# A change to a kernel

A Trainium2 kernel in Tile for eight cores. Each change is traced through the code before it is run; then its result is given, and at the end why.

## The inputs

From the reference program:

~~~python
kernel_name = 'mk_decoder_preln_d1_seqx_r8_6ad89b'
~~~

The reference program's inputs, by name, type and shape, before any split over the cores:

~~~text
x: bfloat16 [16, 128, 256]
ctx_2048: bfloat16 [16, 128, 256]
L0_attn_q_a_w: bfloat16 [256, 192]
L0_attn_q_a_ln_w: bfloat16 [192]
L0_attn_q_b_w: bfloat16 [192, 6144]
L0_attn_kv_a_w: bfloat16 [256, 128]
L0_attn_kv_a_ln_w: bfloat16 [64]
L0_attn_kv_b_w: bfloat16 [64, 8192]
L0_attn_o_w: bfloat16 [4096, 256]
L0_xattn_time_decay: bfloat16 [256]
L0_xattn_time_first: bfloat16 [256]
L0_ffn_Wr: bfloat16 [256, 8]
L0_ffn_Wg: bfloat16 [8, 256, 176]
L0_ffn_Wu: bfloat16 [8, 256, 176]
L0_ffn_Wd: bfloat16 [8, 176, 256]
L0_ffn_Sg: bfloat16 [256, 704]
L0_ffn_Su: bfloat16 [256, 704]
L0_ffn_Sd: bfloat16 [704, 256]
L0_ffn_Wsg: bfloat16 [256, 1]
~~~

## The kernel

This version passes the check below.

~~~python
import numpy as np
import ml_dtypes
from concourse import mybir
import concourse.bass as bass
F32 = mybir.dt.float32
BF16 = mybir.dt.bfloat16
ACT = mybir.ActivationFunctionType
ALU = mybir.AluOpType
AX = mybir.AxisListType
GROUPS = [list(range(8))]
NEG = -1.0e30
A8 = ("core_a", "core_b", "hbm")
def input_shard_spec():
    return {
        "x": (A8, None, None),
        "ctx_2048": (A8, None, None),
        "L0_attn_q_b_w": (None, A8),
        "L0_attn_kv_b_w": (None, A8),
        "L0_attn_o_w": (A8, None),
    }
def _tables():
    t = np.arange(128, dtype=np.float64)
    inv = 1.0 / 10000.0 ** (np.arange(0, 64, 2, dtype=np.float64) / 64)
    ang = t[:, None] * inv[None, :]
    cos, sin = np.cos(ang), np.sin(ang)
    f32 = np.concatenate([np.eye(128), cos, cos, -sin, sin], axis=1).astype(np.float32)
    bf = np.concatenate([np.eye(128), np.tile(cos.T, (4, 1)), np.tile(sin.T, (4, 1))], axis=1)
    sel = np.zeros((9, 17 * 128))
    for f in range(1408):
        sel[f // 176, f] = 0.5
    sel[8, 1408:2112] = 0.5
    return f32, bf.astype(ml_dtypes.bfloat16), sel.astype(ml_dtypes.bfloat16)
def kernel(tc, ins, outs):
    nc = tc.nc
    out = outs[0]
    g = lambda n: ins["L0_" + n][tuple(slice(None) for _ in ins["L0_" + n].shape)]
    tabf_np, tabb_np, sel_np = _tables()
    tabf_d = nc.inline_tensor(tabf_np, name="tabf")
    tabb_d = nc.inline_tensor(tabb_np, name="tabb")
    sel_d = nc.inline_tensor(sel_np, name="seltab")
    with (
        tc.sbuf_pool(name="w", bufs=1) as W,
        tc.sbuf_pool(name="s1", bufs=1) as S1,
        tc.sbuf_pool(name="s2", bufs=2) as S2,
        tc.sbuf_pool(name="s3", bufs=3) as S3,
        tc.sbuf_pool(name="s4", bufs=4) as S4,
        tc.psum_pool(name="psc", bufs=4) as PSC,
        tc.psum_pool(name="ppt", bufs=1) as PPT,
        tc.psum_pool(name="ppo", bufs=1) as PPO,
        tc.psum_pool(name="pmm", bufs=2) as PMM,
    ):
        def mmt(shape, dt=F32):
            return PMM.tile(shape, dt, tag="mm", name="mm")
        def sct(shape, dt=F32):
            return PSC.tile(shape, dt, tag="sc", name="sc")
        allR = W.tile([128, 8, 2, 4, 64], BF16, name="allR")
        allL = W.tile([128, 8, 2, 4, 64], BF16, name="allL")
        allV = W.tile([128, 8, 2, 256], BF16, name="allV")
        qaT = W.tile([128, 2, 2, 128], BF16, name="qaT")
        nc.vector.memset(allR[96:128], 0.0)
        nc.gpsimd.memset(allL[96:128, 0:4], 0.0)
        nc.vector.memset(allL[96:128, 4:8], 0.0)
        nc.vector.memset(qaT[96:128], 0.0)
        mhalf = W.tile([128, 4], F32, name="mhalf")
        nc.gpsimd.memset(mhalf[:], -0.5)
        one4 = W.tile([128, 4], F32, name="one4")
        nc.gpsimd.memset(one4[:], 1.0)
        warm_ = W.tile([128, 4], F32, name="warmpow")
        nc.gpsimd.tensor_tensor(out=warm_[:], in0=one4[:], in1=mhalf[:], op=ALU.pow)
        with tc.block(schedule_with_timeline_sim=True):
            qb = W.tile([96, 2, 768], BF16, name="qb")
            kvb = W.tile([64, 4, 256], BF16, name="kvb")
            ow = W.tile([128, 4, 256], BF16, name="ow")
            tabb = W.tile([128, 384], BF16, name="tabb")
            tabf = W.tile([128, 256], F32, name="tabf")
            xs = W.tile([128, 2, 256], BF16, name="xs")
            wa = W.tile([128, 2, 320], BF16, name="wa")
            nc.sync.dma_start(out=xs[:], in_=ins["x"][:, :, :].rearrange("b t c -> t b c"))
            nc.scalar.dma_start(out=tabb[:], in_=tabb_d[:, :])
            nc.sync.dma_start(out=qb[:], in_=g("attn_q_b_w").rearrange("(k p) n -> p k n", p=96))
            nc.scalar.dma_start(out=kvb[:], in_=g("attn_kv_b_w").rearrange("r (h n) -> r h n", h=4))
            nc.sync.dma_start(out=wa[:, :, 0:192], in_=g("attn_q_a_w").rearrange("(p k) n -> p k n", k=2))
            nc.scalar.dma_start(out=wa[:, :, 192:320], in_=g("attn_kv_a_w").rearrange("(p k) n -> p k n", k=2))
            nc.scalar.dma_start(out=ow[:], in_=g("attn_o_w").rearrange("(h p) n -> p h n", p=128))
            nc.sync.dma_start(out=tabf[:], in_=tabf_d[:, :])
            qln = W.tile([96, 2], BF16, name="qln")
            nc.sync.dma_start(out=qln[:], in_=g("attn_q_a_ln_w").rearrange("(k p) -> p k", p=96), allow_slow_non_contiguous=True)
            kln = W.tile([128, 64], BF16, name="kln")
            nc.sync.dma_start(out=kln[:], in_=g("attn_kv_a_ln_w").unsqueeze(0).to_broadcast([128, 64]))
            cx = W.tile([128, 2, 256], BF16, name="cx")
            nc.sync.dma_start(out=cx[:], in_=ins["ctx_2048"][:, :, :].rearrange("b t c -> t b c"))
            tdb = W.tile([128, 2, 2], BF16, name="tdb")
            nc.sync.dma_start(out=tdb[:, 0, :], in_=g("xattn_time_decay").rearrange("(p k) -> p k", k=2))
            nc.sync.dma_start(out=tdb[:, 1, :], in_=g("xattn_time_first").rearrange("(p k) -> p k", k=2))
            wr = W.tile([128, 2, 9], BF16, name="wr")
            nc.sync.dma_start(out=wr[:, :, 0:8], in_=g("ffn_Wr").rearrange("(p k) n -> p k n", k=2), allow_slow_non_contiguous=True)
            nc.sync.dma_start(out=wr[:, :, 8:9], in_=g("ffn_Wsg").rearrange("(p k) n -> p k n", k=2), allow_slow_non_contiguous=True)
            sel = W.tile([128, 17, 128], BF16, name="sel")
            wg = W.tile([128, 2, 2176], BF16, name="wg")
            wu = W.tile([128, 2, 2176], BF16, name="wu")
            wd = W.tile([128, 17, 256], BF16, name="wd")
            def load_ffn(after):
                ds = []
                for (dst, rt, sh) in ((wg, "ffn_Wg", "ffn_Sg"), (wu, "ffn_Wu", "ffn_Su")):
                    for k in range(2):
                        ds.append(nc.sync.dma_start(
                            out=dst[:, k, 0:1408].rearrange("p (e f) -> p e f", e=8),
                            in_=g(rt).rearrange("e (p k) f -> k p e f", k=2)[k],
                        ))
                    ds.append(nc.sync.dma_start(out=dst[:, :, 1408:2112], in_=g(sh).rearrange("(p k) f -> p k f", k=2)))
                ds.append(nc.sync.dma_start(out=wd[:, 0:11, :], in_=g("ffn_Wd").rearrange("e f n -> (e f) n").rearrange("(j p) n -> p j n", p=128)))
                ds.append(nc.sync.dma_start(out=wd[:, 11:16, :], in_=g("ffn_Sd")[0:640, :].rearrange("(j p) n -> p j n", p=128)))
                ds.append(nc.sync.dma_start(out=wd[0:64, 16, :], in_=g("ffn_Sd")[640:704, :]))
                for d in ds:
                    tc.add_manual_dep(d.ins, after.ins.name, mybir.DependencyInfo(mybir.DependencyClass.Sync, mybir.DependencyReason.DATA), reason="weights after the exchange")
            identb = tabb[:, 0:128]
            cosT = tabb[:, 128:256]
            sinT = tabb[:, 256:384]
            identf = tabf[:, 0:128]
            cosK = tabf[:, 128:192]
            sinK = tabf[:, 192:256]
            def after(inst, dep):
                tc.add_manual_dep(inst.ins, dep.ins.name, mybir.DependencyInfo(mybir.DependencyClass.NoSync, mybir.DependencyReason.DATA), reason="order")
            def rsq(dst, src, eps, n, nm):
                tmp = S1.tile([128, 4], F32, name="rsqtmp" + nm)
                nc.gpsimd.tensor_scalar(out=tmp[:, 0:n], in0=src, scalar1=eps, scalar2=None, op0=ALU.add)
                return nc.gpsimd.tensor_tensor(out=dst, in0=tmp[:, 0:n], in1=mhalf[:, 0:n], op=ALU.pow)
            def layernorm(src, dst, nm):
                st = S1.tile([128, 6], F32, name="st_" + nm)
                nc.vector.bn_stats(out=st[:], in_=src)
                mv = S1.tile([128, 2], F32, name="mv_" + nm)
                nc.vector.bn_aggr(out=mv[:], in_=st[:])
                rs = S1.tile([128, 1], F32, name="rs_" + nm)
                rsq(rs[:], mv[:, 1:2], 1e-5, 1, nm)
                nmr = S1.tile([128, 1], F32, name="nmr_" + nm)
                nc.gpsimd.tensor_scalar(out=nmr[:], in0=mv[:, 0:1], scalar1=rs[:], scalar2=-1.0, op0=ALU.mult, op1=ALU.mult)
                nc.scalar.activation(dst, src, ACT.Identity, scale=rs[:], bias=nmr[:])
            def warm(src, n):
                pw_ = PPO.tile([128, 256], F32, tag="po", name="po")
                for _ in range(n):
                    nc.tensor.matmul(pw_[:], lhsT=identb, rhs=src, start=True, stop=True)
            CK = W.tile([128, 2, 65], BF16, name="CK")
            nc.gpsimd.memset(CK[:, :, 64:65], 1.0)
            KT = W.tile([128, 2, 3, 128], BF16, name="KT")
            vT = W.tile([128, 2, 2, 128], F32, name="vT")
            qlnf = W.tile([96, 2], F32, name="qlnf")
            kd = W.tile([128, 2, 3, 2, 64], BF16, name="kdA")
            sc = W.tile([128, 2, 2], F32, name="sclA")
            ss = W.tile([128, 2, 2], F32, name="ssA")
            pqs = [None, None]
            def make_k(b):
                pq = pqs[b]
                r1 = S2.tile([128, 64], F32, name="r1")
                r2 = S2.tile([128, 64], F32, name="r2")
                rs = rsA[b][:]
                nc.vector.scalar_tensor_tensor(out=r1[:], in0=pq[:, 64:128], scalar=rs, in1=cosK, op0=ALU.mult, op1=ALU.mult)
                nc.vector.scalar_tensor_tensor(out=r2[:, 0:32], in0=pq[:, 96:128], scalar=rs, in1=sinK[:, 0:32], op0=ALU.mult, op1=ALU.mult)
                nc.vector.scalar_tensor_tensor(out=r2[:, 32:64], in0=pq[:, 64:96], scalar=rs, in1=sinK[:, 32:64], op0=ALU.mult, op1=ALU.mult)
                nc.vector.tensor_tensor(out=kd[:, b, 1, 0, :], in0=r1[:], in1=r2[:], op=ALU.add)
                nc.vector.tensor_copy(kd[:, b, 2, 0, 0:32], kd[:, b, 1, 0, 32:64])
                nc.vector.tensor_scalar(out=kd[:, b, 2, 0, 32:64], in0=kd[:, b, 1, 0, 0:32], scalar1=-1.0, scalar2=None, op0=ALU.mult)
                nc.vector.scalar_tensor_tensor(out=kd[:, b, 0, 0, :], in0=pq[:, 0:64], scalar=sc[:, b, 1:2], in1=kln[:], op0=ALU.mult, op1=ALU.mult)
                nc.vector.tensor_copy(kd[:, b, :, 1, :], kd[:, b, :, 0, :])
                cp = nc.gpsimd.tensor_copy(CK[:, b, 0:64], kd[:, b, 0, 0, :])
                pt = PPT.tile([128, 3, 128], BF16, tag="pt", name="pt")
                for j in range(3):
                    nc.tensor.transpose(pt[:, j, :], kd[:, b, j, :, :].rearrange("p a d -> p (a d)"), identb)
                return nc.vector.tensor_copy(KT[:, b, :, :], pt[:]), cp
            mineR = W.tile([96, 2, 4, 64], BF16, name="mineR")
            mineL = W.tile([96, 2, 4, 64], BF16, name="mineL")
            mineV = W.tile([128, 2, 256], BF16, name="mineV")
            qT = W.tile([128, 4, 2, 96], BF16, name="qT")
            kvT = W.tile([128, 2, 4, 64], BF16, name="kvT")
            qb4 = qb[:].rearrange("p k (h n) -> p k h n", h=4)
            xn = [W.tile([128, 256], BF16, name="xnA%d" % b) for b in range(2)]
            xnT = [W.tile([128, 2, 128], BF16, name="xnT%d" % b) for b in range(2)]
            stA = [W.tile([128, 6], F32, name="stA%d" % b) for b in range(2)]
            mvA = [W.tile([128, 2], F32, name="mvA%d" % b) for b in range(2)]
            rsA = [W.tile([128, 1], F32, name="rsA%d" % b) for b in range(2)]
            qa = [W.tile([128, 192], BF16, name="qaA%d" % b) for b in range(2)]
            def ln_stats(b):
                nc.vector.bn_stats(out=stA[b][:], in_=xs[:, b, :])
                nc.vector.bn_aggr(out=mvA[b][:], in_=stA[b][:])
            epsv = [W.tile([128, 1], F32, name="epsv%d" % b) for b in range(2)]
            kvf = W.tile([128, 128], F32, name="kvf")
            def center(b):
                nc.vector.tensor_scalar(out=xn[b][:], in0=xs[:, b, :], scalar1=mvA[b][:, 0:1], scalar2=None, op0=ALU.subtract)
            def scales(b):
                nc.gpsimd.tensor_scalar(out=epsv[b][:], in0=mvA[b][:, 1:2], scalar1=1e-6, scalar2=1e-11, op0=ALU.mult, op1=ALU.add)
                rsq(rsA[b][:], mvA[b][:, 1:2], 1e-5, 1, "A%d" % b)
            def x_transpose(b):
                pt = sct([128, 2, 128], BF16)
                for k in range(2):
                    nc.tensor.transpose(pt[:, k, :], xn[b][:, k::2], identb)
                nc.vector.tensor_copy(xnT[b][:], pt[:])
            def qkv(b):
                pq_ = sct([128, 320])
                for k in range(2):
                    nc.tensor.matmul(pq_[:], lhsT=xnT[b][:, k, :], rhs=wa[:, k, :], start=(k == 0), stop=(k == 1))
                return pq_
            def squares(b, pq_):
                junk = S2.tile([128, 192], BF16, name="junk")
                nc.scalar.activation(junk[:], pq_[:, 0:192], ACT.Square, scale=192.0 ** -0.5, accum_out=ss[:, b, 0:1])
                junk = S2.tile([128, 192], BF16, name="junk")
                nc.scalar.activation(junk[:, 0:64], pq_[:, 192:256], ACT.Square, scale=0.125, accum_out=ss[:, b, 1:2])
                rsq(sc[:, b, :], ss[:, b, :], epsv[b][:], 2, "B%d" % b)
            def q_scale(b, pq_):
                nc.scalar.activation(qa[b][:], pq_[:, 0:192], ACT.Copy, scale=sc[:, b, 0:1])
            def q_transpose(b):
                ptq = sct([96, 2, 128], BF16)
                for k in range(2):
                    nc.tensor.transpose(ptq[:, k, :], qa[b][:, 96 * k:96 * k + 96], identb)
                nc.scalar.activation(qaT[0:96, 0, b, :], ptq[:, 0, :], ACT.Copy, scale=qlnf[:, 0:1])
                return nc.vector.tensor_scalar(out=qaT[0:96, 1, b, :], in0=ptq[:, 1, :], scalar1=qlnf[:, 1:2], scalar2=None, op0=ALU.mult)
            EARLY = {mybir.EngineType.PE, mybir.EngineType.Activation, mybir.EngineType.DVE, mybir.EngineType.Pool}
            with tc.manual_schedule(engines=EARLY), tc.collective(replica_groups=GROUPS, shared_outs=[allR[0:96], allL[0:96], allV[:]], sems=3) as cc:
                sems = cc.sems
                def share(dst, src, p, sem):
                    return cc.remote_dma_broadcast_einops(
                        dst.rearrange("p r %s -> p r (%s)" % (p, p)), src[:].rearrange("p %s -> p (%s)" % (p, p)),
                        remote_sem=sem, repeat="R p f -> S p R f")
                ln_stats(0)
                nc.vector.tensor_copy(mineR[:], qb4[:, :, :, 128:192])
                center(0)
                psq = sct([128, 4, 2, 96], BF16)
                for h in range(4):
                    for k in range(2):
                        nc.tensor.transpose(psq[:, h, k, :], qb[:, k, h * 192:h * 192 + 128], identb[0:96, 0:96])
                iR = share(allR[0:96], mineR, "k h n", sems[0])
                x_transpose(0)
                scales(0)
                ln_stats(1)
                nc.vector.tensor_copy(qT[:], psq[:])
                psk = sct([128, 2, 4, 64], BF16)
                for h in range(4):
                    for v in range(2):
                        nc.tensor.transpose(psk[:, v, h, :], kvb[:, h, v * 128:v * 128 + 128], identb[0:64, 0:64])
                pq0 = qkv(0)
                nc.vector.tensor_copy(kvT[:], psk[:])
                squares(0, pq0)
                pw = mmt([96, 2, 4, 64])
                for h in range(4):
                    for k in range(2):
                        nc.tensor.matmul(pw[:, k, h, :], lhsT=qT[:, h, k, :], rhs=kvT[:, 0, h, :], start=True, stop=True)
                center(1)
                nc.vector.tensor_copy(mineL[:], pw[:])
                iL = share(allL[0:96], mineL, "k h n", sems[1])
                x_transpose(1)
                nc.vector.tensor_scalar(out=qlnf[:], in0=qln[:], scalar1=192.0 ** -0.5, scalar2=None, op0=ALU.mult)
                q_scale(0, pq0)
                pv = mmt([128, 2, 256])
                for h in range(4):
                    r0 = 64 * (h % 2)
                    nc.tensor.matmul(pv[r0:r0 + 64, h // 2, :], lhsT=kvT[:, 1, h, :], rhs=ow[:, h, :], start=True, stop=True)
                pq1 = qkv(1)
                q_transpose(0)
                nc.vector.tensor_copy(mineV[:], pv[:])
                iV = share(allV[:], mineV, "k n", sems[2])
                scales(1)
                squares(1, pq1)
                q_scale(1, pq1)
                nc.scalar.copy(kvf[:], pq1[:, 192:320])
                pqs[0] = pq0[:, 192:320]
                pqs[1] = kvf[:]
                for (dst, sem, inc) in zip((allR[0:96], allL[0:96], allV[:]), sems, (iR, iL, iV)):
                    cc.wait_inc(sem, inc, acquire=[dst])
            Qlat = W.tile([128, 2, 16, 128], BF16, name="Qlat")
            Qc = W.tile([128, 2, 16, 128], BF16, name="Qc")
            Qs = W.tile([128, 2, 16, 128], BF16, name="Qs")
            RC = W.tile([128, 2, 32], F32, name="RC")
            def proj(dst, src, b, gi):
                for i in range(4):
                    R, hp = 2 * gi + i // 2, i % 2
                    for k in range(2):
                        nc.tensor.matmul(
                            dst[:, i, :], lhsT=src[:, R, k, 2 * hp:2 * hp + 2, :].rearrange("p h n -> p (h n)"), rhs=qaT[:, k, b, :],
                            start=(k == 0), stop=(k == 1))
            def prj(b, gi):
                pX = sct([128, 4, 128])
                proj(pX, allR, b, gi)
                if gi % 2 or b:
                    src = S2.tile([128, 4, 128], BF16, name="X")
                    nc.scalar.copy(src[:], pX[:])
                else:
                    src = pX
                for (dst, tab) in ((Qc, cosT), (Qs, sinT)):
                    nc.vector.tensor_tensor(
                        out=dst[:, b, 4 * gi:4 * gi + 4, :], in0=src[:], in1=tab.unsqueeze(1).to_broadcast([128, 4, 128]), op=ALU.mult)
                pL = mmt([128, 4, 128])
                proj(pL, allL, b, gi)
                nc.scalar.copy(Qlat[:, b, 4 * gi:4 * gi + 4, :], pL[:])
            oT = W.tile([128, 2, 16, 128], BF16, name="oT")
            PTs, ons = {}, {}
            def scores(b, gi):
                sps = [sct([128, 4, 128]) for _ in range(2)]
                for j, Qx in enumerate((Qlat, Qc, Qs)):
                    for par in range(2):
                        r0 = 64 * par
                        nc.tensor.matmul(sps[par][:], lhsT=KT[r0:r0 + 64, b, j, :], rhs=Qx[r0:r0 + 64, b, 4 * gi:4 * gi + 4, :],
                                         start=(j == 0), stop=(j == 2))
                for par in range(2):
                    PT = S4.tile([128, 4, 128], BF16, name="PT")
                    nc.scalar.activation(PT[:], sps[par][:], ACT.Exp)
                    mk = nc.gpsimd.affine_select(out=PT[:], in_=PT[:], pattern=[[0, 4], [1, 128]], base=0, channel_multiplier=-1, compare_op=ALU.is_ge, fill=0.0)
                    masks.append(mk)
                    PTs[b, gi, par] = PT
            masks = []
            def pv_(b, gi):
                on = S3.tile([128, 4, 2, 64], BF16, name="on")
                ons[b, gi] = on
                for par in range(2):
                    PT = PTs[b, gi, par]
                    po = mmt([128, 4, 65])
                    for i in range(4):
                        nc.tensor.matmul(po[:, i, :], lhsT=PT[:, i, :], rhs=CK[:, b, :], start=True, stop=True)
                    rc = RC[:, b, gi * 8 + par * 4:gi * 8 + par * 4 + 4]
                    nc.vector.reciprocal(rc, po[:, :, 64])
                    nc.vector.tensor_tensor(out=on[:, :, par, :], in0=po[:, :, 0:64], in1=rc.unsqueeze(2).to_broadcast([128, 4, 64]), op=ALU.mult)
            def otr(b, gi):
                on = ons[b, gi]
                pt = PPT.tile([128, 4, 128], BF16, tag="pt", name="pt")
                for i in range(4):
                    nc.tensor.transpose(pt[:, i, :], on[:, i, :, :].rearrange("p a d -> p (a d)"), identb)
                if b == 0:
                    nc.vector.tensor_copy(oT[:, b, 4 * gi:4 * gi + 4, :], pt[:])
                else:
                    nc.scalar.copy(oT[:, b, 4 * gi:4 * gi + 4, :], pt[:])
            prj(0, 0)
            anchor_k, anchor_p = make_k(0)
            prj(0, 1)
            xn2T = W.tile([128, 2, 2, 128], BF16, name="xn2T")
            x2 = W.tile([128, 2, 256], F32, name="x2")
            CT = W.tile([128, 2, 128], BF16, name="CT")
            x1s = [W.tile([128, 256], F32, name="x1_%d" % b) for b in range(2)]
            kns = [W.tile([128, 256], F32, name="kn_%d" % b) for b in range(2)]
            Ds = [W.tile([128, 4, 2, 128], F32, name="D_%d" % b) for b in range(2)]
            def post(b):
                def bnk(shape, dt=F32):
                    if b == 0:
                        return PPO.tile(shape, dt, tag="po", name="po")
                    return PPT.tile(shape, dt, tag="pt", name="pt")
                pp = bnk([128, 256])
                for pr in range(16):
                    nc.tensor.matmul(pp[:], lhsT=oT[:, b, pr, :], rhs=allV[:, pr // 2, pr % 2, :], start=(pr == 0), stop=(pr == 15))
                x1, kn, D = x1s[b], kns[b], Ds[b]
                nc.vector.tensor_tensor(out=x1[:], in0=pp[:], in1=xs[:, b, :], op=ALU.add)
                layernorm(x1[:], kn[:], "x%d" % b)
                yield
                pk = bnk([128, 2, 128])
                for k in range(2):
                    nc.tensor.transpose(pk[:, k, :], kn[:, k::2], identf)
                kT = S1.tile([128, 2, 128], F32, name="kT_%d" % b)
                nc.scalar.copy(kT[:], pk[:])
                kU = S1.tile([128, 2, 128], F32, name="kU_%d" % b)
                for k in range(2):
                    nc.scalar.activation(kU[:, k, :], pk[:, k, :], ACT.Identity, bias=tdf[:, 1, k:k + 1])
                PP = S1.tile([128, 2, 129], F32, name="PP_%d" % b)
                AA = S1.tile([128, 2, 129], F32, name="AA_%d" % b)
                BB = S1.tile([128, 2, 129], F32, name="BB_%d" % b)
                after(nc.gpsimd.memset(PP[:, :, 0:1], -1e38), anchor_p)
                after(nc.gpsimd.memset(AA[:, :, 0:1], 0.0), anchor_p)
                after(nc.gpsimd.memset(BB[:, :, 0:1], 0.0), anchor_p)
                for k in range(2):
                    nc.vector.tensor_tensor_scan(out=PP[:, k, 1:129], data0=wdec[:, k:k + 1].to_broadcast([128, 128]), data1=pk[:, k, :], initial=-1e38, op0=ALU.add, op1=ALU.max)
                Q = S1.tile([128, 2, 128], F32, name="Q_%d" % b)
                prev, cur = PP[:, :, 0:128], PP[:, :, 1:129]
                for k in range(2):
                    nc.vector.scalar_tensor_tensor(out=D[:, 0, k, :], in0=PP[:, k, 0:128], scalar=wdec[:, k:k + 1], in1=PP[:, k, 1:129], op0=ALU.add, op1=ALU.subtract)
                nc.gpsimd.tensor_tensor(out=D[:, 1], in0=kT[:], in1=cur, op=ALU.subtract)
                yield
                E = S1.tile([128, 4, 2, 128], F32, name="E_%d" % b)
                nc.scalar.activation(E[:, 0:2], D[:, 0:2], ACT.Exp)
                nc.gpsimd.tensor_tensor(out=Q[:], in0=prev, in1=kU[:], op=ALU.subtract)
                nc.scalar.activation(D[:, 2], Q[:], ACT.Relu, scale=-1.0)
                nc.scalar.activation(D[:, 3], Q[:], ACT.Relu)
                nc.scalar.activation(E[:, 2:4], D[:, 2:4], ACT.Exp, scale=-1.0)
                AV = S1.tile([128, 2, 128], F32, name="AV_%d" % b)
                nc.gpsimd.tensor_tensor(out=AV[:], in0=E[:, 1], in1=vT[:, b], op=ALU.mult)
                n1 = D[:, 0]
                n2 = D[:, 1]
                d1 = D[:, 2]
                for k in range(2):
                    nc.vector.tensor_tensor_scan(out=BB[:, k, 1:129], data0=E[:, 0, k, :], data1=E[:, 1, k, :], initial=0.0, op0=ALU.mult, op1=ALU.add)
                nc.gpsimd.tensor_tensor(out=n2, in0=E[:, 3], in1=vT[:, b], op=ALU.mult)
                nc.vector.tensor_tensor(out=d1, in0=E[:, 2], in1=BB[:, :, 0:128], op=ALU.mult)
                nc.vector.tensor_tensor(out=d1, in0=d1, in1=E[:, 3], op=ALU.add)
                for k in range(2):
                    nc.vector.tensor_tensor_scan(out=AA[:, k, 1:129], data0=E[:, 0, k, :], data1=AV[:, k, :], initial=0.0, op0=ALU.mult, op1=ALU.add)
                nc.gpsimd.tensor_tensor(out=n1, in0=E[:, 2], in1=AA[:, :, 0:128], op=ALU.mult)
                nc.gpsimd.tensor_tensor(out=n1, in0=n1, in1=n2, op=ALU.add)
                y = D[:, 3]
                for k in range(2):
                    nc.vector.reciprocal(d1[:, k], d1[:, k])
                nc.vector.tensor_tensor(out=y, in0=n1, in1=d1, op=ALU.mult)
                yield
                py = bnk([128, 128, 2])
                for k in range(2):
                    nc.tensor.transpose(py[:, :, k], y[:, k, :], identf)
                nc.vector.tensor_tensor(out=x2[:, b, :], in0=py.rearrange("p c k -> p (c k)"), in1=x1[:], op=ALU.add)
                xn2 = S1.tile([128, 256], F32, name="xn2_%d" % b)
                layernorm(x2[:, b, :], xn2, "f%d" % b)
                pt = bnk([128, 2, 128])
                for k in range(2):
                    nc.tensor.transpose(pt[:, k, :], xn2[:, k::2], identf)
                xf = S1.tile([128, 2, 128], F32, name="xf_%d" % b)
                nc.scalar.copy(xf[:], pt[:])
                nc.gpsimd.tensor_copy(xn2T[:, :, b, :], xf[:])
                pr_ = bnk([128, 9])
                for k in range(2):
                    nc.tensor.matmul(pr_[:], lhsT=xf[:, k, :], rhs=wrf[:, k, :], start=(k == 0), stop=(k == 1))
                lg = pr_
                m8 = S1.tile([128, 8], F32, name="m8_%d" % b)
                nc.vector.max(out=m8[:], in_=lg[:, 0:8])
                C9 = C9s[b]
                nmx = S1.tile([128, 1], F32, name="nmx_%d" % b)
                nc.vector.tensor_scalar(out=nmx[:], in0=m8[:, 0:1], scalar1=-1.0, scalar2=None, op0=ALU.mult)
                ex = S1.tile([128, 8], F32, name="ex_%d" % b)
                sm = S1.tile([128, 2], F32, name="sm_%d" % b)
                nc.scalar.activation(ex[:], lg[:, 0:8], ACT.Exp, bias=nmx[:], accum_out=sm[:, 0:1])
                nc.scalar.activation(sm[:, 1:2], lg[:, 8:9], ACT.Tanh, scale=0.5)
                nc.gpsimd.tensor_scalar(out=C9[:, 8:9], in0=sm[:, 1:2], scalar1=0.5, scalar2=0.5, op0=ALU.mult, op1=ALU.add)
                msk = S1.tile([128, 8], F32, name="msk_%d" % b)
                nc.vector.tensor_scalar(out=msk[:], in0=lg[:, 0:8], scalar1=m8[:, 1:2], scalar2=None, op0=ALU.is_ge)
                rcp = S1.tile([128, 1], F32, name="rcp_%d" % b)
                nc.vector.reciprocal(rcp[:], sm[:, 0:1])
                nc.vector.scalar_tensor_tensor(out=C9[:, 0:8], in0=ex[:], scalar=rcp[:], in1=msk[:], op0=ALU.mult, op1=ALU.mult)
                pt = bnk([128, 128], BF16)
                nc.tensor.transpose(pt[:], C9[:], identb)
                nc.scalar.copy(CT[:, b, :], pt[:])
                yield
            def exact_attention(b):
                mask = Ds[b][:, 0, 0, :]
                nc.gpsimd.memset(mask, 0.0)
                nc.gpsimd.affine_select(out=mask, in_=mask, pattern=[[-1, 128]], base=0, channel_multiplier=1, compare_op=ALU.is_ge, fill=NEG)
                def bank():
                    if b == 0:
                        return PPO.tile([128, 4, 128], BF16, tag="po", name="po")
                    return PPT.tile([128, 4, 128], BF16, tag="pt", name="pt")
                with tc.For_i(0, 16, 4) as g4:
                    on = S3.tile([128, 4, 2, 64], BF16, name="on")
                    Qg = [S3.tile([128, 4, 128], BF16, name=n) for n in ("th", "gs", "cm")]
                    for (q, Qx) in zip(Qg, (Qlat, Qc, Qs)):
                        nc.vector.tensor_copy(q[:], Qx[:, b, bass.ds(g4, 4), :])
                    for par in range(2):
                        r0 = 64 * par
                        sq = sct([128, 4, 128])
                        for i in range(4):
                            for j in range(3):
                                nc.tensor.matmul(sq[:, i, :], lhsT=Qg[j][r0:r0 + 64, i, :],
                                                 rhs=KT[r0:r0 + 64, b, j, :], start=(j == 0), stop=(j == 2))
                        sm = S1.tile([128, 4, 2, 128], F32, name="E_%d" % b).rearrange("p a c t -> p (a c t)")[:, 0:512].rearrange("p (a t) -> p a t", a=4)
                        nc.vector.tensor_tensor(out=sm, in0=sq[:], in1=mask.unsqueeze(1).to_broadcast([128, 4, 128]), op=ALU.add)
                        mx = S1.tile([128, 4], F32, name="mx")
                        nc.vector.reduce_max(out=mx[:], in_=sm, axis=AX.X)
                        nc.vector.tensor_scalar(out=mx[:], in0=mx[:], scalar1=-1.0, scalar2=None, op0=ALU.mult)
                        P = S2.tile([128, 4, 128], BF16, name="X")
                        for i in range(4):
                            nc.scalar.activation(P[:, i, :], sm[:, i, :], ACT.Exp, bias=mx[:, i:i + 1])
                        pt = bank()
                        for i in range(4):
                            nc.tensor.transpose(pt[:, i, :], P[:, i, :], identb)
                        PT = S4.tile([128, 4, 128], BF16, name="PT")
                        nc.vector.tensor_copy(PT[:], pt[:])
                        po = mmt([128, 4, 65])
                        for i in range(4):
                            nc.tensor.matmul(po[:, i, :], lhsT=PT[:, i, :], rhs=CK[:, b, :], start=True, stop=True)
                        rc = S1.tile([128, 4], F32, name="mx")
                        nc.vector.reciprocal(rc[:], po[:, :, 64])
                        nc.vector.tensor_tensor(out=on[:, :, par, :], in0=po[:, :, 0:64], in1=rc[:].unsqueeze(2).to_broadcast([128, 4, 64]), op=ALU.mult)
                    pt = bank()
                    for i in range(4):
                        nc.tensor.transpose(pt[:, i, :], on[:, i, :, :].rearrange("p a d -> p (a d)"), identb)
                    nc.vector.tensor_copy(oT[:, b, bass.ds(g4, 4), :], pt[:])
            badi = W.tile([1, 1], mybir.dt.int32, name="badi")
            def sums_unsafe():
                fc = S1.tile([128, 2, 32], F32, name="fc")
                fl = S1.tile([128, 1], F32, name="fl")
                nc.vector.tensor_scalar(out=fc[:], in0=RC[:], scalar1=1e-20, scalar2=1e20, op0=ALU.max, op1=ALU.min)
                nc.vector.tensor_tensor(out=fc[:], in0=fc[:], in1=RC[:], op=ALU.not_equal)
                nc.vector.tensor_reduce(out=fl[:], in_=fc[:], axis=AX.XY, op=ALU.max)
                pf = mmt([1, 1])
                nc.tensor.matmul(pf[:], lhsT=fl[:], rhs=one4[:, 0:1], start=True, stop=True)
                nc.vector.tensor_copy(badi[:], pf[:])
            def redo_if(done):
                bad = nc.values_load(badi[0:1, 0:1], min_val=0, max_val=128)
                with tc.If(bad > 0):
                    for b in range(2):
                        exact_attention(b)
                        p = post(b)
                        for _ in range(done[b]):
                            next(p)
            hT = W.tile([128, 17, 2, 128], BF16, name="hT")
            fin = W.tile([128, 2, 256], BF16, name="fin")
            allO = [W.tile([128, 8, 256], BF16, name="allO%d" % b) for b in range(2)]
            def ffn(b):
                pd = mmt([128, 256])
                def cols(t, a, n):
                    return t[:, a:a + n]
                def tiles(t, a, n):
                    return t[:, a:a + n, b, :]
                def up(j0, m):
                    pg, pu, pc = sct([128, 4, 128]), sct([128, 4, 128]), mmt([128, 4, 128])
                    for (dst, w_) in ((pg, wg), (pu, wu)):
                        for i in range(m):
                            j = j0 + i
                            for k in range(2):
                                nc.tensor.matmul(dst[:, i, :], lhsT=cols(w_[:, k, :], 128 * j, 128), rhs=xn2T[:, k, b, :], start=(k == 0), stop=(k == 1))
                    for i in range(m):
                        nc.tensor.matmul(pc[:, i, :], lhsT=cols(sel[:].rearrange("p j f -> p (j f)"), 128 * (j0 + i), 128), rhs=CT[:, b, :], start=True, stop=True)
                    th = S3.tile([128, 4, 128], BF16, name="th")
                    nc.scalar.activation(th[:, 0:m], pg[:, 0:m], ACT.Tanh, scale=0.5)
                    gs = S3.tile([128, 4, 128], BF16, name="gs")
                    nc.scalar.copy(gs[:, 0:m], pg[:, 0:m])
                    cm = S3.tile([128, 4, 128], BF16, name="cm")
                    nc.scalar.copy(cm[:, 0:m], pc[:, 0:m])
                    gu = S3.tile([128, 4, 128], BF16, name="gu")
                    nc.vector.scalar_tensor_tensor(out=gu[:, 0:m], in0=th[:, 0:m], scalar=1.0, in1=pu[:, 0:m], op0=ALU.add, op1=ALU.mult)
                    gc = S3.tile([128, 4, 128], BF16, name="gc")
                    if b == 0:
                        nc.gpsimd.tensor_tensor(out=gc[:, 0:m], in0=gs[:, 0:m], in1=cm[:, 0:m], op=ALU.mult)
                        nc.vector.tensor_tensor(out=tiles(hT, j0, m), in0=gu[:, 0:m], in1=gc[:, 0:m], op=ALU.mult)
                    else:
                        nc.vector.tensor_tensor(out=gc[:, 0:m], in0=gs[:, 0:m], in1=gu[:, 0:m], op=ALU.mult)
                        nc.vector.tensor_tensor(out=tiles(hT, j0, m), in0=gc[:, 0:m], in1=cm[:, 0:m], op=ALU.mult)
                def down(j0):
                    for j in range(j0, min(j0 + 4, 17)):
                        nc.tensor.matmul(pd[:], lhsT=hT[:, j, b, :], rhs=wd[:, j, :], start=(j == 0), stop=(j == 16))
                up(0, 4)
                for j0 in range(4, 17, 4):
                    up(j0, min(4, 17 - j0))
                    down(j0 - 4)
                down(16)
                nc.vector.tensor_tensor(out=fin[:, b, :], in0=pd[:], in1=x2[:, b, :], op=ALU.add)
            def send(b):
                with tc.collective(replica_groups=GROUPS, shared_outs=[allO[b][:]], sems=1) as cc:
                    (so,) = cc.sems
                    io = cc.remote_dma_broadcast_einops(allO[b][:], fin[:, b, :], remote_sem=so, repeat="R p f -> S p R f")
                    cc.wait_inc(so, io, acquire=[allO[b][:]])
                nc.sync.dma_start(out=out[:, :, :].rearrange("(r b) t c -> b t r c", r=8)[b], in_=allO[b][:])
            def att(u):
                if u < 8:
                    scores(u // 4, u % 4)
                if 2 <= u + 2 < 8:
                    prj((u + 2) // 4, (u + 2) % 4)
                if 0 <= u - 1 < 8:
                    pv_((u - 1) // 4, (u - 1) % 4)
                if 0 <= u - 2:
                    otr((u - 2) // 4, (u - 2) % 4)
            p0, p1 = post(0), post(1)
            att(0)
            q_transpose(1)
            anchor_k, anchor_p = make_k(1)
            load_ffn(anchor_k)
            att(1)
            att(2)
            att(3)
            att(4)
            anchor_p = masks[-1]
            pt = sct([128, 2, 2, 128], BF16)
            for b in range(2):
                for k in range(2):
                    nc.tensor.transpose(pt[:, b, k, :], cx[:, b, k::2], identb)
            nc.scalar.copy(vT[:], pt[:])
            after(nc.gpsimd.memset(sel[:], 0.0), anchor_p)
            nc.scalar.dma_start(out=sel[0:9], in_=sel_d[:, :].rearrange("e (j f) -> e j f", j=17))
            after(nc.gpsimd.memset(wg[:, :, 2112:2176], 0.0), anchor_p)
            after(nc.gpsimd.memset(wu[:, :, 2112:2176], 0.0), anchor_p)
            after(nc.gpsimd.memset(wd[64:128, 16, :], 0.0), anchor_p)
            tdf = W.tile([128, 2, 2], F32, name="tdf")
            after(nc.vector.tensor_copy(tdf[:], tdb[:]), anchor_k)
            wrf = W.tile([128, 2, 9], F32, name="wrf")
            after(nc.vector.tensor_copy(wrf[:], wr[:]), anchor_k)
            wdec = W.tile([128, 2], F32, name="wdec")
            nc.scalar.activation(wdec[:], tdf[:, 0, :], ACT.Exp)
            nc.vector.tensor_scalar(out=wdec[:], in0=wdec[:], scalar1=-1.0, scalar2=None, op0=ALU.mult)
            C9s = [W.tile([128, 128], BF16, name="C9_%d" % b) for b in range(2)]
            for b in range(2):
                after(nc.gpsimd.memset(C9s[b][:], 0.0), anchor_p)
            att(5)
            next(p0)
            att(6)
            att(7)
            att(8)
            att(9)
            next(p0)
            next(p0)
            next(p1)
            sums_unsafe()
            redo_if((3, 1))
            next(p0)
            next(p1)
            next(p1)
            next(p1)
            ffn(0)
            send(0)
            ffn(1)
            send(1)
~~~

## The check

Each version is built for the chip and then run in the instruction-level simulator with its race detector on. The run must end, and the outputs must be finite and agree with the reference within bounds. A version can fail by a data race, a semaphore race, a deadlock, NaN or inf, wrong values, a read of memory that it has not written, or a refusal by the build. The simulator fills memory that was never written with NaN and refuses most reads of bytes that still belong to an earlier tile. Tile gives a tile its slot at its first write; tiles of one tag take their slots in the order in which the code first writes them, while other ready work may be reordered; a deadlock over slots is found when the kernel is built.

## Change 1, to the kernel above

~~~diff
--- before.py
+++ after.py
@@ -583,10 +583,10 @@
             att(8)
             att(9)
             next(p0)
-            next(p0)
             next(p1)
             sums_unsafe()
-            redo_if((3, 1))
+            redo_if((2, 1))
+            next(p0)
             next(p0)
             next(p1)
             next(p1)
~~~

### Trace

1. The diff has one hunk, in two places.
   - `next(p0)` is removed before `sums_unsafe()`, and the call becomes `redo_if((2, 1))`.
   - A `next(p0)` is added directly after `redo_if`. Touched: the third segment of `post(0)`, the W tiles `Ds[0]`, `vT`, and S1 tags `kU_0`, `PP_0`, `AA_0`, `BB_0`, `Q_0`, `E_0`, `AV_0`. No shape or semaphore line changes.

2. Trip count of the generator `p0`. The first `next(p0)` after `att(5)` ends at the yield after `layernorm(x1[:], kn[:], ...)`. The one after `att(9)` runs the second segment: `pk`, `kT`, `kU`, `PP`, `AA`, `BB`, the PP scan, `D[:, 0]`, `D[:, 1]`. After `redo_if` come the third segment (E, Q, scans, y) and the fourth (py, x2, router). Total four, as before. The redo replays 2 segments for b=0 and 1 for b=1, which equals the outer progress. The counts agree.

3. Question: does the state that segment 3 reads survive the `If`? Values that cross the second yield:
   - `D[:, 0:2]`: D is `Ds[0]`, one W tile shared by the outer `post(0)` and the redo's `post(0)`. The redo overwrites it with `mask` and then rewrites both planes in segment 2. Fine by name.
   - `x1s[0]`, `vT`: W tiles, shared. Fine.
   - `kU`, `PP`, `AA`, `BB`: each is `S1.tile(..., name="PP_%d" % b)` and the like, created per call of `post`. S1 has `bufs=1`, so each tag has one slot.

4. Which of these are read after the `If`, by the outer generator's objects?
   - `nc.gpsimd.tensor_tensor(out=Q[:], in0=prev, in1=kU[:], op=ALU.subtract)` reads outer `PP` through `prev`, and outer `kU`.
   - The BB scan writes `BB[:, k, 1:129]`, and `in1=BB[:, :, 0:128]` reads column 0, set by the segment 2 memset.
   - `in1=AA[:, :, 0:128]` does the same for AA.
   So the outer kU_0, PP_0, AA_0 and BB_0 are all live across the `If`.

5. What the redo does with these tags. In `redo_if`, `p = post(b)` with two `next(p)` for b=0 makes new tiles of the same tags. Their first writes are the kU activation, `memset(PP[:, :, 0:1], -1e38)`, `memset(AA...)`, `memset(BB...)`. With one slot per tag, PP_0's new tile needs the outer PP_0 released, and release depends on every accessor, including the `Q` subtraction traced after the `If`.

6. Question: could the scheduler bring segment 3 ahead of the `If` and free the slots? `nc.scalar.activation(E[:, 0:2], D[:, 0:2], ACT.Exp)` reads `Ds[0]` after the redo writes it, so it must follow the block. The `Q` subtraction itself reads only PP and kU, so its position is less bound. But the BB scan takes `data0=E[:, 0, k, :]` and E comes from that Exp, so the outer BB_0 and AA_0 cannot be released before the `If`. The block is scheduled as one unit, so nothing outside may be interleaved between its instructions either. The cycle is: redo's BB_0 memset waits for the outer BB_0 release; that waits for the segment 3 scan; that waits for E, for D, for the block holding the memset.

7. Does the same cycle exist in the passing version? There segment 3 is traced before `redo_if((3, 1))`, so the last reads of PP_0, AA_0, BB_0, kU_0 and E_0 precede the block. Of the earlier segments' values, segment 4 takes only `y = D[:, 3]` and `x1`, both W, across it. For `p1`, one segment is done; x1, kn and D of b=1 are W tiles. That boundary carries no S1 tile; the new one carries four.

8. Remaining tags. `Q_0` is named in segment 2 but first written in segment 3, so the outer Q takes its slot after the block; the redo's Q is never written. `E_0` inside `exact_attention` is finished before the outer E is first written. PPO's `po` holds `pk`, last read in segment 2, and `py` is first written in segment 4. These close.

9. Weighing: the taken branch matters only at run time, but slots are assigned when the kernel is built, so the cycle over AA_0 and BB_0 is met on every schedule, before any wrong value or stale read can arise. The forecast is a slot deadlock found at build.

Verdict before the run: it deadlocks (chance of passing: 4 in 100).

### Result

The version deadlocked.

~~~text
concourse.bass_interp.DeadlockException: Deadlock detected!
Tile AA_0_1086 (needed by I-942, BassTileConditionalBlock from kernel.py::486) is waiting for a slot of tag 'AA_0' (without tag= or offset=, a tile's tag is its name) of pool 's1' (bufs=1); all of that tag's slots are held by AA_0_880.
If the tiles on a line above must be live at the same time, raise bufs= for their tag or give some of them another tag.
Core 0, ins I-1232, InstActivation from kernel.py::372 deadlocked waiting for instruction I-1096, InstTensorTensor from kernel.py::369 to complete in instruction I-1232
Core 0, ins I-1232, InstActivation from kernel.py::372 deadlocked waiting for instruction I-1094, InstTensorScalarPtr from kernel.py::368 to complete in instruction I-1232
Core 0, ins I-1232, InstActivation from kernel.py::372 deadlocked waiting for instruction I-1095, InstTensorScalarPtr from kernel.py::368 to complete in instruction I-1232
Core 0, ins I-1232, InstActivation from kernel.py::372 deadlocked waiting for instruction I-1018, InstTensorTensor from kernel.py::452 to start in instruction I-1232
Core 0, ins I-1236, InstActivation from kernel.py::376 deadlocked waiting for instruction I-1018, InstTensorTensor from kernel.py::452 to start in instruction I-1236
Core 0, ins I-1238, InstTensorTensor from kernel.py::378 deadlocked waiting for instruction I-1232, InstActivation from kernel.py::372 to complete in instruction I-1238
Core 0, ins I-1239, InstTensorScalarPtr from kernel.py::383 deadlocked waiting for instruction I-1232, InstActivation from kernel.py::372 to complete in instruction I-1239
Core 0, ins I-1240, InstTensorScalarPtr from kernel.py::383 deadlocked waiting for instruction I-1232, InstActivation from kernel.py::372 to complete in instruction I-1240
Core 0, ins I-1241, InstTensorTensor from kernel.py::384 deadlocked waiting for instruction I-1236, InstActivation from kernel.py::376 to complete in instruction I-1241
Core 0, ins I-1241, InstTensorTensor from concourse/kern
~~~

## Trying a fix

Step 6 found this cycle: AA_0_1086 is the redo's tile and AA_0_880 the outer one, with bufs=1. A repair must carry kU, PP, AA and BB across the block as shared tiles; a second slot would leave segment 3 reading values from before the redo.

~~~diff
--- before.py
+++ after.py
@@ -335,4 +335,8 @@
             kns = [W.tile([128, 256], F32, name="kn_%d" % b) for b in range(2)]
             Ds = [W.tile([128, 4, 2, 128], F32, name="D_%d" % b) for b in range(2)]
+            kUs = [W.tile([128, 2, 128], F32, name="kU_%d" % b) for b in range(2)]
+            PPs = [W.tile([128, 2, 129], F32, name="PP_%d" % b) for b in range(2)]
+            AAs = [W.tile([128, 2, 129], F32, name="AA_%d" % b) for b in range(2)]
+            BBs = [W.tile([128, 2, 129], F32, name="BB_%d" % b) for b in range(2)]
             def post(b):
                 def bnk(shape, dt=F32):
@@ -352,10 +356,8 @@
                 kT = S1.tile([128, 2, 128], F32, name="kT_%d" % b)
                 nc.scalar.copy(kT[:], pk[:])
-                kU = S1.tile([128, 2, 128], F32, name="kU_%d" % b)
+                kU = kUs[b]
                 for k in range(2):
                     nc.scalar.activation(kU[:, k, :], pk[:, k, :], ACT.Identity, bias=tdf[:, 1, k:k + 1])
-                PP = S1.tile([128, 2, 129], F32, name="PP_%d" % b)
-                AA = S1.tile([128, 2, 129], F32, name="AA_%d" % b)
-                BB = S1.tile([128, 2, 129], F32, name="BB_%d" % b)
+                PP, AA, BB = PPs[b], AAs[b], BBs[b]
                 after(nc.gpsimd.memset(PP[:, :, 0:1], -1e38), anchor_p)
                 after(nc.gpsimd.memset(AA[:, :, 0:1], 0.0), anchor_p)
@@ -363,5 +365,4 @@
                 for k in range(2):
                     nc.vector.tensor_tensor_scan(out=PP[:, k, 1:129], data0=wdec[:, k:k + 1].to_broadcast([128, 128]), data1=pk[:, k, :], initial=-1e38, op0=ALU.add, op1=ALU.max)
-                Q = S1.tile([128, 2, 128], F32, name="Q_%d" % b)
                 prev, cur = PP[:, :, 0:128], PP[:, :, 1:129]
                 for k in range(2):
@@ -369,4 +370,5 @@
                 nc.gpsimd.tensor_tensor(out=D[:, 1], in0=kT[:], in1=cur, op=ALU.subtract)
                 yield
+                Q = S1.tile([128, 2, 128], F32, name="Q_%d" % b)
                 E = S1.tile([128, 4, 2, 128], F32, name="E_%d" % b)
                 nc.scalar.activation(E[:, 0:2], D[:, 0:2], ACT.Exp)
~~~

The redo now rewrites the same four tiles that segment 3 reads, so no slot is awaited and the Q subtraction must follow the block. The tiles move from S1 to W at equal size, so the space total stands. Q is created where it is written, which leaves no unwritten tile in the redo. The outer E_0 follows the redo's E_0 as E_1 already does. A further fault hidden behind the first is the small risk. Chance of passing: 91 in 100.

The patched version passed the check.

The run confirms that the build orders the block and that the check passes; the patched version was not run on a chip, and no printed line shows whether the run took the redo branch. The patch cures the fault and keeps the change. It gives up the freedom to run the outer `Q` subtraction before the block. Moving `Q = S1.tile(...)` was tested only with the rest, so its need is not proven. The try says that a repair must share all four tiles, and that is too strict. The values in kU and in PP have to come from the redo. AA and BB carry only the zeros of column 0 over the block, so tiles made and cleared in segment 3 would serve for them; that form was not run.

## Why change 1 failed

The deciding rule comes from the code and the message: a tag of `s1` has one slot, its release waits for all accessors of the tile, and the block is scheduled as a unit. A cycle closes when the block first writes a new tile of such a tag while the earlier tile still has an access, by work that depends on the block. Before the change, the third `next(p0)` stood ahead of `redo_if((3, 1))` and put the last accesses first.

On a chip. The build stops while the instructions are being ordered, so no program exists and nothing reaches a chip.

The trace in hindsight. The forecast of change 1 was right, by the true cause, and step 6 decided it. One clause of step 8 is false, though the verdict does not turn on it: in the failing version the outer Q need not take its slot after the block. Its subtraction reads only the outer PP and kU, separate tiles that the block does not write, so it can run first and release them. For the same reason steps 4 and 7 are right about four tiles only by the order of the code: AA_0 and BB_0 alone must be held across the block. If only AA and BB were shared, Q would read the outer PP and kU, and after a taken redo it would rest on values from before it. The patched version shares all four, so Q follows the block there. Steps 2, 6 and 9 hold.

To carry over. When a suspended generator's resume point moves across a Tile `If` whose body runs the same code, list every tag with a tile first written before the block and still accessed after it. Check whether the body writes more new tiles of that tag than the held ones leave slots for, and whether the later accesses depend on the body. Where the body recomputes such a value, share one tile, so that the later reads see the recomputed value.
